# A change to a kernel

A Trainium2 kernel in raw Bass for eight cores. Each change is traced through the code before it is run; then its result is given, and at the end why.

## The inputs

From the reference program:

~~~python
kernel_name = 'mk_adaln_d1_jaxref_1024_99edf8'
def setup_inputs(seed: int = 0):
    np.random.seed(seed)
    _w = jnp.asarray
    def _L0_attn_setup():
        import jax, jax.numpy as jnp
        import numpy as np
        DIM, HEADS, HEAD_DIM, FEAT, WS = (1024, 8, 128, 64, 7)
        B, N = (2, 4096)
        key = jax.random.key(seed)
        k0, k1, k2, k3, k4 = jax.random.split(key, 5)
        x = jax.random.normal(k0, (B, N, DIM), jnp.float32)
        w_qkv = jax.random.normal(k1, (DIM, 3 * DIM), jnp.float32) / np.sqrt(DIM)
        proj = jnp.linalg.qr(jax.random.normal(k2, (HEAD_DIM, FEAT), jnp.float32))[0]
        w_out = jax.random.normal(k3, (DIM, DIM), jnp.float32) / np.sqrt(DIM)
        b_out = jax.random.normal(k4, (DIM,), jnp.float32) * 0.01
        return {'x': x, 'w_qkv': w_qkv, 'proj': proj, 'w_out': w_out, 'b_out': b_out}
    _L0_attn_in = _L0_attn_setup()
    def _L0_ffn_setup():
        import jax, jax.numpy as jnp
        import numpy as np
        EPS = 1e-12
        def rms_norm(t, gamma):
            n = jnp.maximum(jnp.linalg.norm(t, axis=-1, keepdims=True), EPS)
            scale = jnp.sqrt(jnp.asarray(t.shape[-1], t.dtype))
            return t / n * scale * gamma
        key = jax.random.key(seed)
        ks = jax.random.split(key, 4)
        b, s, d = (4, 4096, 1024)
        e, t = (8, 512)
        hidden = 4 * d
        return {'x': jax.random.normal(ks[0], (b, s, d), dtype=jnp.float32), 'gamma_x': jnp.ones((d,), dtype=jnp.float32), 'gamma_slot': jnp.ones((d,), dtype=jnp.float32), 'slot_embeds': jax.random.normal(ks[1], (e, t, d), dtype=jnp.float32), 'w1': jax.random.normal(ks[2], (d, hidden), dtype=jnp.float32) * (1.0 / np.sqrt(d)), 'w2': jax.random.normal(ks[3], (hidden, d), dtype=jnp.float32) * (1.0 / np.sqrt(hidden))}
    _L0_ffn_in = _L0_ffn_setup()
    _L0_c = _w((lambda *s: np.random.randn(*s).astype(np.float32) * 0.05)(8, 1024))
    _L0_wmod = _w((lambda *s: np.random.randn(*s).astype(np.float32) * 0.05)(1024, 6 * 1024) * (1024 ** -0.5))
    _d = {
        "L0_attn_x": _L0_attn_in["x"],
        "L0_attn_w_qkv": _L0_attn_in["w_qkv"],
        "L0_attn_proj": _L0_attn_in["proj"],
        "L0_attn_w_out": _L0_attn_in["w_out"],
        "L0_attn_b_out": _L0_attn_in["b_out"],
        "L0_ffn_gamma_x": _L0_ffn_in["gamma_x"],
        "L0_ffn_gamma_slot": _L0_ffn_in["gamma_slot"],
        "L0_ffn_slot_embeds": _L0_ffn_in["slot_embeds"],
        "L0_ffn_w1": _L0_ffn_in["w1"],
        "L0_ffn_w2": _L0_ffn_in["w2"],
        "L0_c": _L0_c,
        "L0_wmod": _L0_wmod,
    }
    _x0 = _d["L0_attn_x"]
    _d["L0_attn_x"] = jax.random.normal(jax.random.fold_in(jax.random.key(seed), 1), (8, 2048, 1024), dtype=_x0.dtype)
    del _x0
    return _d
~~~

## The kernel

This version passes the check below. Parts that the changes do not touch are left out, as marked.

~~~python
import math
import numpy as np
import ml_dtypes
from contextlib import ExitStack
import concourse.bass as bass
import concourse.mybir as mybir
from concourse.bass_utils import run_bass_kernel_spmd
F32 = mybir.dt.float32
BF16 = mybir.dt.bfloat16
AF = mybir.ActivationFunctionType
ALU = mybir.AluOpType
AX = mybir.AxisListType
N = 2048
D = 1024
NT = N // 128
# ... lines 16 to 19 left out
S = 4096
SC = S // 128
# ... lines 22 to 66 left out
def build():
# ... lines 68 to 92 left out
    dr["L_sp"] = nc.dram_tensor("L_sp", [SC, 128, N], F32, kind="Internal").ap()
# ... lines 94 to 96 left out
    dr["pr_sp"] = nc.dram_tensor("pr_sp", [128, SC * D], BF16, kind="Internal").ap()
# ... lines 98 to 100 left out
    with g:
# ... lines 102 to 107 left out
        def sem(name):
            return g.enter_context(nc.semaphore(name))
# ... lines 110 to 116 left out
        rscale_all = sb("rscale_all", (128, SC), F32)
        ssq_se = sb("ssq_se", (128, SC), F32)
# ... lines 119 to 916 left out
                        phi_exp(s // 4 + 1, 2 * (s % 4) + 1)
                    if 1 <= s <= NA:
                        z_log(s - 1, 0)
                        z_inv(s - 1, 0)
                        z_log(s - 1, 1)
                        z_inv(s - 1, 1)
                    if 0 <= t1 < NT:
                        e.wait_ge(h_ok, t1 + 1)
                        e.activation(trash[:], h_t[t1 % 2], AF.Square, scale=1.0 / 32,
                                     accum_out=qh[:, t1:t1 + 1]).then_inc(sqh_ok, 1)
                    if t2 >= 0:
                        e.wait_ge(x_mm, X_NO[("t", t2)] + 1)
                        e.activation(xn_v[:, :, t2 * 128:(t2 + 1) * 128],
                                     bt2.rearrange("p (j n) -> p j n", n=128), AF.Copy
                                     ).then_inc(x_ev, 1)
                    if 1 <= s < 9:
                        e.wait_ge(sx_in, 16 * s)
                        e.activation(se_x, se_x, AF.Square, scale=1.0 / 32,
                                     accum_out=ssq_se[:, s - 1:s]).then_inc(se_sq, 1)
                    if s == 10:
                        e.wait_ge(se_mx, 1)
                        e.activation(ssq_se[:, 0:8], ssq_se[:, 0:8], AF.Ln, scale=2.0 ** 40
                                     ).then_inc(se_ln, 1)
                        e.wait_ge(se_ln, 1)
                        e.activation(rscale_all[:, 0:8], ssq_se[:, 0:8], AF.Exp, scale=-0.5,
                                     bias=l20_col[:, 0:1]).then_inc(rs_ok, 1)
        g_front.close()
        reg_f = sb("reg_f", (128, 16 * D), BF16)
        reg_a = sb("reg_a", (128, 16 * D), BF16)
        reg_s = sb("reg_s", (128, 2 * DJ * 512), BF16)
        reg_e = sb("reg_e", (128, 2 * N), BF16)
        m_run = sb("m_run", (128, N), F32)
        rm_rep = sb("rm_rep", (128, N), F32)
        nmx = sb("nmx", (128, SC), F32)
        zsum = sb("zsum", (128, SC), F32)
        rz = sb("rz", (128, NT), F32)
        rm_col = sb("rm_col", (128, NT), F32)
        bank = [ps("bank%d" % i, (128, 512), F32) for i in range(8)]
        se_g = [reg_h[:, i * 4096:(i + 1) * 4096] for i in range(2)]
        l_sb = [reg_h[:, 8192 + i * 4096:8192 + (i + 1) * 4096].bitcast(F32) for i in range(2)]
        a_sm = [reg_e[:, i * N:(i + 1) * N] for i in range(2)]
        a_tm = [reg_a[:, i * 8192:(i + 1) * 8192] for i in range(2)]
        sl = [reg_s[:, i * 4096:(i + 1) * 4096] for i in range(2)]
        p_t = [bank[4 + i][:, 0:512].bitcast(BF16) for i in range(2)]
        def w1_at(hc, j):
            r = reg_f if hc < 16 else xn_fm
            c = (hc % 16) * 1024 + j * 128
            return r[:, c:c + 128]
        w2_home = [a_tm[0], a_tm[1], xn_tm[:, 0:8192], xn_tm[:, 8192:16384]]
        def w2_at(hc, half):
            c = (hc % 8) * 1024 + half * 512
            return w2_home[hc // 8][:, c:c + 512]
        def proc_at(sc, half):
            r = reg_f if sc < 16 else xn_fm
            c = (sc % 16) * 1024 + half * 512
            return r[:, c:c + 512]
        p_stage = [reg_e[:, i * 1024:(i + 1) * 1024] for i in range(4)]
        l_ring = ([reg_e[:, 0:4096].bitcast(F32), m_run[:, 0:2048]]
                  + [xn_tm[:, i * 4096:(i + 1) * 4096].bitcast(F32) for i in range(4)]
                  + [reg_a[:, i * 4096:(i + 1) * 4096].bitcast(F32) for i in range(2)])
        w_blk = [reg_s[:, 0:8192], reg_h[:, 0:8192], reg_h[:, 8192:16384]]
        x2_t = [reg_a[:, 8192 + i * 2048:8192 + (i + 1) * 2048].bitcast(F32) for i in range(2)]
        o_t = [reg_a[:, 12288 + i * 2048:12288 + (i + 1) * 2048].bitcast(F32) for i in range(2)]
        z_sl = sb("z_sl", (128, CB), F32)
        gb_rep = sb("gb_rep", (128, D), F32)
        zg_t = reg_a[:, 8192:9216].bitcast(F32)
        gb_w = reg_a[:, 8192:16384]
        gb_silu = reg_s[:, 4096:5120]
        se_st = [rm_rep[:, i * D:(i + 1) * D] for i in range(2)]
        st_in = [sem("st_in%d" % i) for i in range(2)]
        gbw_in = sem("gbw_in")
        gbs_ok = sem("gbs_ok")
        gb_mm = sem("gb_mm")
        gb_ok = sem("gb_ok")
        l_mm = sem("l_mm")
        l_cp = sem("l_cp")
        l_out = [sem("l_out%d" % i) for i in range(2)]
        nm_ok = sem("nm_ok")
        m_ok = sem("m_ok")
        ex_ok = sem("ex_ok")
# ... lines 997 to 1002 stand in the diff
        sl_in = [sem("sl_in%d" % i) for i in range(2)]
        w1_in = [sem("w1_in%d" % i) for i in range(4)]
        w2_in = [sem("w2_in%d" % i) for i in range(4)]
        h_mm = sem("h_mm")
        h_act = sem("h_act")
        p_mm = sem("p_mm")
        p_ev = sem("p_ev")
        pr_out = [sem("pr_out%d" % i) for i in range(4)]
        pr_in = [sem("pr_in%d" % i) for i in range(3)]
        rt_mm = sem("rt_mm")
        rd_ok = sem("rd_ok")
        rb_mm = sem("rb_mm")
        rb_ev = sem("rb_ev")
        lb_in = [sem("lb_in%d" % i) for i in range(8)]
        sub_ok = sem("sub_ok")
        w_ok = sem("w_ok")
        zs_ok = sem("zs_ok")
        z_mm = sem("z_mm")
        rz_ok = sem("rz_ok")
        o_mm = sem("o_mm")
        o_ev = sem("o_ev")
# ... lines 1024 to 1029 stand in the diff
            return n % 2 if n < 4 else 2 + (n - 4) % 6
        def ring_use(n):
            return n // 2 if n < 4 else (n - 4) // 6
        with nc.Block("moe") as blk:
            @blk.sync
            def _(e):
                def load_slots(i):
                    if i >= 10:
# ... lines 1038 to 1043 stand in the diff
                    e.wait_ge(l_cp, 4 * i + 4)
# ... lines 1045 to 1050 stand in the diff
                        e.dma_start(dr["sl_sp"][gq], sl[gq % 2]).then_inc(sl_out[gq % 2], 16)
                e.wait_ge(l_mm, 4 * SC)
                e.wait_ge(w1_cv, 128)
                for k in range(2):
                    e.dma_start(xn_fm[:, k * 8192:(k + 1) * 8192],
                                dr["w1_bf"][:, (k + 2) * 8192:(k + 3) * 8192]
                                ).then_inc(w1_in[k + 2], 16)
                e.wait_ge(w2_cv, 256)
                e.wait_ge(d_mm, 56)
                e.dma_start(w2_home[0], dr["w2_bf"][:, 0:8192]).then_inc(w2_in[0], 16)
                e.wait_ge(d_mm, 64)
                for k in range(1, 4):
                    e.dma_start(w2_home[k], dr["w2_bf"][:, k * 8192:(k + 1) * 8192]
                                ).then_inc(w2_in[k], 16)
                for i in range(2):
                    e.wait_ge(sl_out[i], 16 * 3)
                for k in range(8):
                    if k >= 1 and k + 1 < 8:
                        e.wait_ge(h_mm, HC * k)
                        e.dma_start(sl[(k + 1) % 2], dr["sl_sp"][GO[k + 1]]
                                    ).then_inc(sl_in[(k + 1) % 2], 16)
                    if k == 7:
                        for i in range(4):
                            e.wait_ge(pr_out[i], 16 * 7)
                        e.wait_ge(h_mm, HC * 7 + 16)
                        e.dma_start(reg_f[:], dr["pr_sp"][:, 0:16 * D]).then_inc(pr_in[0], 16)
                        e.wait_ge(h_mm, HC * 8)
                        e.dma_start(xn_fm[:, 0:4 * D], dr["pr_sp"][:, 16 * D:20 * D]
                                    ).then_inc(pr_in[1], 16)
                        e.dma_start(xn_fm[:, 8 * D:16 * D], dr["pr_sp"][:, 24 * D:32 * D]
                                    ).then_inc(pr_in[2], 16)
                    else:
                        for st in range(4):
                            t = 4 * k + st
                            e.wait_ge(p_ev, 2 * t + 2)
                            c = slot_of(k, st) * D
                            e.dma_start(dr["pr_sp"][:, c:c + D], p_stage[st]
                                        ).then_inc(pr_out[st], 16)
                e.wait_ge(p_mm, SC)
                for n in range(4, 4 * CNB):
                    if n >= 10:
                        e.wait_ge(w_ok, n - 5)
                    b, c = n // 4, n % 4
                    e.dma_start(l_ring[ring_at(n)].rearrange("p (s t) -> p s t", t=CB),
                                dr["L_sp"][8 * c:8 * c + 8, :, b * CB:(b + 1) * CB]
                                .rearrange("s p t -> p s t")).then_inc(lb_in[ring_at(n)], 16)
                for half in range(2):
                    e.wait_ge(o_ev, NT + half)
                    e.dma_start(dr["out"][(NT - 1) * 128:NT * 128, half * 512:(half + 1) * 512],
                                o_t[(NT - 1) % 2][:, half * 512:(half + 1) * 512]
                                ).then_inc(last_out, 16)
                e.wait_ge(last_out, 32)
            @blk.gpsimd
            def _(e):
                def cast_w(n):
                    c = (n % 16) * 2048
                    if n < 8:
                        e.dma_start(reg_f[:, c:c + 2048], dr["w1"][:, c:c + 2048]
                                    ).then_inc(w1_in[n // 4], 16)
                    elif n < 16:
                        e.dma_start(dr["w1_bf"][:, c:c + 2048], dr["w1"][:, c:c + 2048]
                                    ).then_inc(w1_cv, 16)
                    else:
                        e.dma_start(dr["w2_bf"][:, c:c + 2048], dr["w2"][:, c:c + 2048]
                                    ).then_inc(w2_cv, 16)
                e.dma_start(gb_w[:, 0:4096], dr["wmod"][5, 0]).then_inc(gbw_in, 16)
                e.dma_start(gb_w[:, 4096:8192], dr["wmod"][5, 1]).then_inc(gbw_in, 16)
                for i in range(SC):
                    e.wait_ge(l_mm, 4 * i + 4)
                    if i % 4 == 3 and i // 4 + 2 < 8:
                        g_ = i // 4 + 2
                        e.dma_start(se_g[g_ % 2], dr["se_t"][g_]).then_inc(se_in[g_ % 2], 16)
                    if 4 <= i < 12:
                        cast_w(i - 4)
                    elif 12 <= i < 20:
                        cast_w(2 * i - 16)
                        cast_w(2 * i - 15)
                    elif 20 <= i < 28:
                        cast_w(i + 4)
                e.wait_ge(rt_mm, 4)
                for i in range(2):
                    e.wait_ge(l_out[i], 16 * (SC // 2))
                for i in range(4):
                    e.wait_ge(pr_out[i], 16 * 7)
                for n in range(4):
                    if n >= 2:
                        e.wait_ge(w_ok, n - 1)
                    e.dma_start(l_ring[n % 2].rearrange("p (s t) -> p s t", t=CB),
                                dr["L_sp"][8 * n:8 * n + 8, :, 0:CB]
                                .rearrange("s p t -> p s t")).then_inc(lb_in[n % 2], 16)
                e.wait_ge(p_mm, SC)
                for i in range(NT):
                    if i >= 2:
                        e.wait_ge(o_ev, i - 1)
                    e.dma_start(x2_t[i % 2], dr["x2_sp"][i * 128:(i + 1) * 128, :]
                                ).then_inc(x2_in[i % 2], 16)
                    if i >= 1:
                        e.wait_ge(o_ev, i)
                        e.dma_start(dr["out"][(i - 1) * 128:i * 128, :], o_t[(i - 1) % 2]
                                    ).then_inc(o_out[(i - 1) % 2], 16)
                for i in range(2):
                    e.wait_ge(o_out[i], 16 * (NT // 2 - i))
            @blk.tensor
            def _(e):
                def logits(i):
                    for nb in range(4):
                        if i >= 1:
                            e.wait_ge(l_cp, 4 * (i - 1) + nb + 1)
                        for j in range(DJ):
                            if i % 4 == 0 and nb == 0:
                                e.wait_ge(se_fold, 8 * (i // 4) + j + 1)
                            c = j * 512 + (i % 4) * 128
                            mm = e.matmul(bank[nb][:, 0:512], se_g[(i // 4) % 2][:, c:c + 128],
                                          xn_fm[:, j * N + nb * 512:j * N + (nb + 1) * 512],
                                          start=(j == 0), stop=(j == DJ - 1))
# ... lines 1166 to 1174 stand in the diff
                                             a_sm[i % 2][:, nt * 128:(nt + 1) * 128], ident_bf[:])
                        tr.then_inc(t_mm, 1)
# ... lines 1177 to 1183 stand in the diff
                        e.wait_ge(gb_ok, n + 1)
                    for nt in range(NT):
                        mm = e.matmul(bank[6 + n % 2][:, 0:512],
                                      xn_tm[:, nt * D + dt * 128:nt * D + (dt + 1) * 128],
                                      a_tm[q % 2][:, nt * 512:(nt + 1) * 512],
                                      start=(nt == 0), stop=(nt == NT - 1))
                    mm.then_inc(d_mm, 1)
                def hidden(k, hc):
                    u = HC * k + hc
                    if k == 0 and hc % 8 == 0:
                        e.wait_ge(w1_in[hc // 8], 64 if hc < 16 else 16)
                    if hc == 0 and k >= 2:
                        e.wait_ge(sl_in[k % 2], 16 * (k // 2))
                    if hc == 0 and k < 2:
                        e.wait_ge(d_ev, 56 + 8 * k)
                    if u < 4:
                        e.wait_ge(l_cp, 4 * SC - 3 + u)
                    else:
                        e.wait_ge(h_act, u - 3)
                    for j in range(DJ):
                        mm = e.matmul(bank[u % 4][:, 0:512], w1_at(hc, j),
                                      sl[k % 2][:, j * 512:(j + 1) * 512],
                                      start=(j == 0), stop=(j == DJ - 1))
                    mm.then_inc(h_mm, 1)
                def expert_out(k, st):
                    t = 4 * k + st
                    if t == 4:
                        e.wait_ge(rb_ev, 4)
# ... lines 1212 to 1218 stand in the diff
                        if st == 0:
                            e.wait_ge(h_act, HC * k + hc + 1)
                        if t == 0 and hc % 8 == 0:
                            e.wait_ge(w2_in[hc // 8], 16)
                        for half in range(2):
                            mm = e.matmul(bank[4 + 2 * (t % 2) + half][:, 0:512],
                                          reg_h[:, hc * 512 + st * 128:hc * 512 + (st + 1) * 128],
                                          w2_at(hc, half), start=(hc == 0), stop=(hc == HC - 1))
                    mm.then_inc(p_mm, 1)
                def max_transpose():
                    e.wait_ge(p_ev, 8)
                    for q in range(4):
                        for t4 in range(4):
                            c = (q * 4 + t4) * 128
                            tr = e.transpose(bank[4 + q][:, t4 * 128:(t4 + 1) * 128],
                                             m_run[:, c:c + 128], ident_f32[:])
                        tr.then_inc(rt_mm, 1)
                def max_spread():
                    for q in range(4):
                        e.wait_ge(rd_ok, q + 1)
                        mm = e.matmul(bank[4 + q][:, 0:512], ones_f32[:, 0:128],
                                      rm_rep[:, q * 512:(q + 1) * 512], start=True, stop=True)
                        mm.then_inc(rb_mm, 1)
                def combine(i):
                    b, ti = i // 2, i % 2
                    if i == 0:
                        for q in range(3):
                            e.wait_ge(pr_in[q], 16)
                    if i >= 3:
                        e.wait_ge(o_ev, i - 2)
                    elif i == 2:
                        e.wait_ge(p_ev, 2 * 31)
                    if i == NT - 1:
                        for half in range(2):
                            for m, s in enumerate(CORD):
                                mm = e.matmul(bank[2 * (i % 3) + half][:, 0:512],
                                              w_blk[b % 3][:, s * CB + ti * 128:
                                                           s * CB + (ti + 1) * 128],
                                              proc_at(s, half), start=(m == 0),
                                              stop=(m == SC - 1))
                            mm.then_inc(o_mm, 1)
                        return
                    for m, s in enumerate(CORD):
                        if ti == 0 and s % 8 == 0:
                            e.wait_ge(w_ok, 4 * b + s // 8 + 1)
                        if i == 0 and m == SC - 4:
                            e.wait_ge(p_ev, 2 * SC)
                        for half in range(2):
                            mm = e.matmul(bank[2 * (i % 3) + half][:, 0:512],
                                          w_blk[b % 3][:, s * CB + ti * 128:s * CB + (ti + 1) * 128],
                                          proc_at(s, half), start=(m == 0), stop=(m == SC - 1))
                    mm.then_inc(o_mm, 1)
                def denom(b):
                    e.wait_ge(zs_ok, b + 1)
                    if b >= 1:
                        e.wait_ge(rz_ok, b)
                    for ti in range(2):
                        mm = e.matmul(bank[6][:, ti:ti + 1], z_sl[:, ti * 128:(ti + 1) * 128],
                                      ones_f32[:, 0:1], start=True, stop=True)
                    mm.then_inc(z_mm, 1)
                def gate_rows():
                    e.wait_ge(gbw_in, 32)
                    e.wait_ge(gbs_ok, 1)
                    for h in range(2):
                        for kk in range(DJ):
                            c = h * 4096 + kk * 512
                            mm = e.matmul(bank[6 + h][:, 0:512],
                                          gb_silu[:, kk * 128:(kk + 1) * 128],
                                          gb_w[:, c:c + 512],
                                          start=(kk == 0), stop=(kk == DJ - 1))
                        mm.then_inc(gb_mm, 1)
                for i in range(SC):
                    logits(i)
                    if i == 4:
                        gate_rows()
                    if i >= 1:
                        to_tokens(i - 1)
                    if i >= 5:
                        dispatch(2 * (i - 5))
                        dispatch(2 * (i - 5) + 1)
                dispatch(54)
                dispatch(55)
                to_tokens(SC - 1)
                for hc in range(4):
                    hidden(0, hc)
                for n in range(56, 64):
                    dispatch(n)
                for hc in range(4, HC):
                    hidden(0, hc)
                for st in range(4):
                    expert_out(0, st)
                for k in range(1, 8):
                    for hc in range(HC):
                        hidden(k, hc)
                        if k == 1 and hc == 7:
                            max_transpose()
                        if k == 1 and hc == 23:
                            max_spread()
                    for st in range(4):
                        expert_out(k, st)
                for b in range(CNB):
                    combine(2 * b)
                    denom(b)
                    combine(2 * b + 1)
            @blk.vector
            def _(e):
                def fold_se(g_):
                    e.wait_ge(se_in[g_ % 2], 16 * (g_ // 2 + 1))
                    for j in range(DJ):
                        e.tensor_scalar(se_g[g_ % 2][:, j * 512:(j + 1) * 512],
                                        se_g[g_ % 2][:, j * 512:(j + 1) * 512],
                                        gprod_col[:, j:j + 1], None, ALU.mult).then_inc(se_fold, 1)
                def neg_max(i):
                    e.wait_ge(l_cp, 4 * i + 4)
                    e.tensor_reduce(nmx[:, i:i + 1], l_sb[i % 2], AX.X, ALU.max, negate=True
                                    ).then_inc(nm_ok, 1)
                def keep_max(i):
                    if i == 0:
                        e.tensor_copy(m_run[:], l_sb[0]).then_inc(m_ok, 1)
                    else:
                        e.tensor_tensor(m_run[:], m_run[:], l_sb[i % 2], ALU.max).then_inc(m_ok, 1)
                def normalize(i):
                    e.wait_ge(ex_ok, i + 1)
                    e.reciprocal(zsum[:, i:i + 1], zsum[:, i:i + 1])
                    e.drain()
                    e.tensor_scalar(a_sm[i % 2], a_sm[i % 2], zsum[:, i:i + 1], None, ALU.mult
                                    ).then_inc(nrm_ok, 1)
                def ev_tokens(i):
# ... lines 1347 to 1354 stand in the diff
                            p_t[pk].rearrange("p (n s) -> p n s", s=128)).then_inc(t_ev, 1)
                def ev_slots(n):
                    q, dt = n // 8, n % 8
                    e.wait_ge(d_mm, n + 1)
                    if dt == 0 and q >= 2:
                        e.wait_ge(sl_out[q % 2], 16 * (q // 2))
                    e.tensor_scalar(sl[q % 2][:, dt * 512:(dt + 1) * 512], bank[6 + n % 2][:, 0:512],
                                    gx_col[:, dt:dt + 1], None, ALU.mult).then_inc(d_ev, 1)
                def ev_expert(k, st):
                    t = 4 * k + st
                    e.wait_ge(p_mm, t + 1)
                    if k < 7 and k >= 1:
                        e.wait_ge(pr_out[st], 16 * k)
                    for half in range(2):
                        dst = (p_stage[st][:, half * 512:(half + 1) * 512] if k < 7
                               else proc_at(slot_of(k, st), half))
                        e.tensor_tensor(dst, bank[4 + 2 * (t % 2) + half][:, 0:512],
                                        gb_rep[:, half * 512:(half + 1) * 512], ALU.mult
                                        ).then_inc(p_ev, 1)
                def shift(n):
                    b = n // 4
                    e.wait_ge(lb_in[ring_at(n)], 16 * (ring_use(n) + 1))
                    lv = l_ring[ring_at(n)].rearrange("p (s t) -> p s t", t=CB)
                    e.tensor_tensor(lv, lv, rm_rep[:, b * CB:(b + 1) * CB].unsqueeze(1)
                                    .broadcast_to([128, 8, CB]), ALU.subtract).then_inc(sub_ok, 1)
                def denom_sum(b):
                    e.wait_ge(w_ok, 4 * b + 4)
                    if b >= 1:
                        e.wait_ge(z_mm, b)
                    e.tensor_reduce(z_sl[:], w_blk[b % 3].rearrange("p (s t) -> p t s", t=CB),
                                    AX.X, ALU.add).then_inc(zs_ok, 1)
                def denom_rcp(b):
                    e.wait_ge(z_mm, b + 1)
                    e.reciprocal(rz[:, 2 * b:2 * b + 2], bank[6][:, 0:2]).then_inc(rz_ok, 1)
                    e.drain()
                def ev_out(i):
                    e.wait_ge(o_mm, i + 1)
                    e.wait_ge(x2_in[i % 2], 16 * (i // 2 + 1))
                    if i >= 2:
                        e.wait_ge(o_out[i % 2], 16 * (i // 2))
                    for half in range(2):
                        if i == NT - 1 and half == 1:
                            e.wait_ge(o_mm, NT + 1)
                        ev = e.scalar_tensor_tensor(
                            o_t[i % 2][:, half * 512:(half + 1) * 512],
                            bank[2 * (i % 3) + half][:, 0:512], rz[:, i:i + 1],
                            x2_t[i % 2][:, half * 512:(half + 1) * 512], ALU.mult, ALU.add)
                        if half == 1 or i == NT - 1:
                            ev.then_inc(o_ev, 1)
                def gate(h):
                    gm = zg_t[:]
                    gh = gb_rep[:, h * 512:(h + 1) * 512]
                    e.wait_ge(gb_mm, 2)
                    e.tensor_scalar(gm, bank[6 + h][:, 0:512], -1.0, None, ALU.mult)
                    e.drain()
                    e.scalar_tensor_tensor(gm, gm, 0.25, bank[6 + h][:, 0:512], ALU.max, ALU.max)
                    e.drain()
                    e.scalar_tensor_tensor(gh, bank[6 + h][:, 0:512], 0.0, gm,
                                           ALU.is_ge, ALU.mult)
                    e.drain()
                    e.scalar_tensor_tensor(gh, gh, 2.0, gm, ALU.mult, ALU.subtract
                                           ).then_inc(gb_ok, 1)
                def floor_ssq(q):
                    e.wait_ge(se_sq, 4 * q + 4)
                    e.tensor_scalar(ssq_se[:, 4 * q:4 * q + 4], ssq_se[:, 4 * q:4 * q + 4],
                                    QTINY, None, ALU.max).then_inc(se_mx, 1)
                e.tensor_copy(gb_silu.rearrange("p (k o) -> p k o", o=128),
                              silu_bf[:].unsqueeze(2).broadcast_to([128, DJ, 128])
                              ).then_inc(gbs_ok, 1)
                for i in range(SC):
                    neg_max(i)
                    if i >= 1:
                        ev_tokens(i - 1)
                    keep_max(i)
                    normalize(i)
                    if i >= 5:
                        ev_slots(2 * (i - 5))
                        ev_slots(2 * (i - 5) + 1)
                    if i == 4:
                        gate(0)
                        e.drain()
                        gate(1)
                        e.drain()
                    if i % 4 == 2 and i // 4 + 1 < 8:
                        fold_se(i // 4 + 1)
                    if i % 4 == 3 and i // 4 + 2 < 8:
                        floor_ssq(i // 4 + 2)
                ev_slots(54)
                ev_slots(55)
                ev_tokens(SC - 1)
                for n in range(56, 64):
                    ev_slots(n)
                for st in range(4):
                    ev_expert(0, st)
                for q in range(4):
                    e.wait_ge(rt_mm, q + 1)
                    e.tensor_reduce(rm_col[:, 4 * q:4 * q + 4],
                                    bank[4 + q][:, 0:512].rearrange("p (t s) -> p t s", s=128),
                                    AX.X, ALU.max)
                e.drain()
                for nt in range(NT):
                    dg = e.tensor_scalar(rm_rep[:, nt * 128:(nt + 1) * 128], ident_f32[:],
                                         rm_col[:, nt:nt + 1], None, ALU.mult)
                    if nt % 4 == 3:
                        dg.then_inc(rd_ok, 1)
                for q in range(4):
                    e.wait_ge(rb_mm, q + 1)
                    e.tensor_copy(rm_rep[:, q * 512:(q + 1) * 512], bank[4 + q][:, 0:512]
                                  ).then_inc(rb_ev, 1)
                for k in range(1, 7):
                    for st in range(4):
                        ev_expert(k, st)
                e.drain()
                shift(0)
                shift(1)
                ev_expert(7, 0)
                shift(2)
                shift(3)
                ev_expert(7, 1)
                ev_expert(7, 2)
                denom_sum(0)
                ev_expert(7, 3)
                for b in range(CNB):
                    if b + 1 < CNB:
                        for c in range(4):
                            shift(4 * (b + 1) + c)
                    denom_rcp(b)
                    ev_out(2 * b)
                    if b + 1 < CNB:
                        denom_sum(b + 1)
                    ev_out(2 * b + 1)
            @blk.scalar
            def _(e):
                def copy_logits(i):
                    if i >= 2:
                        e.wait_ge(l_out[i % 2], 16 * (i // 2))
                        e.wait_ge(m_ok, i - 1)
                    for nb in range(4):
                        e.wait_ge(l_mm, 4 * i + nb + 1)
                        e.activation(l_sb[i % 2][:, nb * 512:(nb + 1) * 512], bank[nb][:, 0:512],
                                     AF.Copy, scale=rscale_all[:, i:i + 1]).then_inc(l_cp, 1)
# ... lines 1496 to 1502 stand in the diff
                    e.wait_ge(st_in[i % 2], 16 * ((i - 8) // 2 + 1))
                    e.activation(se_st[i % 2], se_st[i % 2], AF.Square, scale=1.0 / 32,
                                 accum_out=ssq_se[:, i:i + 1]).then_inc(se_sq, 1)
                def slot_roots(q):
                    c = ssq_se[:, 4 * q:4 * q + 4]
                    e.wait_ge(se_mx, q)
                    e.activation(c, c, AF.Ln, scale=2.0 ** 40).then_inc(se_ln, 1)
                    e.wait_ge(se_ln, q)
                    e.activation(rscale_all[:, 4 * q:4 * q + 4], c, AF.Exp, scale=-0.5,
                                 bias=l20_col[:, 0:1]).then_inc(rs_ok, 1)
                for i in range(SC):
                    if i % 4 == 0:
                        e.wait_ge(rs_ok, max(1, i // 4))
                    copy_logits(i)
                    exp_logits(i)
                    if i + 8 < SC:
                        square_slots(i + 8)
                    if i % 4 == 3 and i // 4 + 2 < 8:
                        slot_roots(i // 4 + 2)
                e.preload_act_table_set("gelu_and_others")
                for k in range(8):
                    for hc in range(HC):
                        u = HC * k + hc
                        if k == 0 and hc == 16:
                            e.wait_ge(m_ok, SC)
                            for i in range(2):
                                e.wait_ge(l_out[i], 16 * (SC // 2))
                        e.wait_ge(h_mm, u + 1)
                        e.activation(reg_h[:, hc * 512:(hc + 1) * 512], bank[u % 4][:, 0:512],
                                     AF.Gelu).then_inc(h_act, 1)
                e.preload_act_table_set("natural_log_exp_and_others")
                for n in range(4 * CNB):
                    b, c = n // 4, n % 4
                    e.wait_ge(sub_ok, n + 1)
                    if c == 0 and b in (1, 2):
                        e.wait_ge(p_mm, SC)
                    if c == 0 and b >= 3:
                        e.wait_ge(o_mm, 2 * (b - 2))
                        e.wait_ge(zs_ok, b - 2)
                    e.activation(w_blk[b % 3][:, c * 2048:(c + 1) * 2048], l_ring[ring_at(n)],
                                 AF.Exp).then_inc(w_ok, 1)
    return nc
_CACHE = {}
def _consts():
    ident = np.eye(128)
    ones = np.ones((128, 128))
    jl = np.arange(128)[:, None]
    nl = np.arange(QT)[None, :]
    masks = [np.abs(jl + ks(i) - nl - qs(i)) <= 3 for i in (0, 1, NA - 1)]
    return {
        "ident_bf": ident.astype(BF), "ident_f32": ident.astype(np.float32),
        "ones_bf": ones.astype(BF), "ones_f32": ones.astype(np.float32),
        "mask": np.concatenate(masks, axis=1).astype(np.float32),
    }
def make_in_maps(inputs):
    x = np.ascontiguousarray(np.asarray(inputs["L0_attn_x"], np.float32))
    c = np.asarray(inputs["L0_c"], np.float32)
    w_qkv = np.asarray(inputs["L0_attn_w_qkv"], np.float32)
    def rows_first(w):
        return np.ascontiguousarray(
            np.asarray(w, np.float32).reshape(DJ, 128, D).transpose(1, 0, 2).reshape(128, DJ * D))
    def heads_first(w):
        return np.ascontiguousarray(
            w.reshape(DJ, 128, H, 128).transpose(3, 0, 2, 1).reshape(128, DJ * D))
    base = {
        "wv": rows_first(w_qkv[:, 2 * D:3 * D]),
        "wkT": heads_first(w_qkv[:, D:2 * D]),
        "wqT": heads_first(w_qkv[:, 0:D]),
        "proj": np.ascontiguousarray(inputs["L0_attn_proj"], dtype=np.float32),
        "w_out": rows_first(inputs["L0_attn_w_out"]),
        "b_out": np.tile(np.asarray(inputs["L0_attn_b_out"], np.float32).reshape(1, D), (128, 1)),
        "gx_col": np.ascontiguousarray(
            np.asarray(inputs["L0_ffn_gamma_x"], np.float32).reshape(DJ, 128).T),
        "gs_col": np.ascontiguousarray(
            np.asarray(inputs["L0_ffn_gamma_slot"], np.float32).reshape(DJ, 128).T),
        "slot_embeds": np.ascontiguousarray(
            np.asarray(inputs["L0_ffn_slot_embeds"], np.float32).reshape(S, D)),
        "se_t": np.ascontiguousarray(
            np.asarray(inputs["L0_ffn_slot_embeds"], np.float32).reshape(8, 512, DJ, 128)
            .transpose(0, 3, 2, 1).reshape(8, 128, DJ * 512)),
# ... lines 1583 to 1606 left out
~~~

## The check

Each version is built for the chip and then run in the instruction-level simulator with its race detector on. The run must end, and the outputs must be finite and agree with the reference within bounds. A version can fail by a data race, a semaphore race, a deadlock, NaN or inf, wrong values, a read of memory that it has not written, or a refusal by the build. The simulator fills memory that was never written with NaN and refuses most reads of bytes that still belong to an earlier tile.

## Change 1, to the kernel above

~~~diff
--- before.py
+++ after.py
@@ -997,6 +997,7 @@
         nrm_ok = sem("nrm_ok")
         t_mm = sem("t_mm")
         t_ev = sem("t_ev")
+        td_in = [sem("td_in%d" % i) for i in range(2)]
         d_mm = sem("d_mm")
         d_ev = sem("d_ev")
         sl_out = [sem("sl_out%d" % i) for i in range(2)]
@@ -1024,6 +1025,12 @@
         x2_in = [sem("x2_in%d" % i) for i in range(2)]
         o_out = [sem("o_out%d" % i) for i in range(2)]
         last_out = sem("last_out")
+        def by_dma(i):
+            return 4 <= i < SC - 1
+        def tm_count(i):
+            return sum(1 if by_dma(k) else 2 for k in range(i + 1))
+        def td_count(i):
+            return 128 * sum(1 for k in range(i % 2, i + 1, 2) if by_dma(k))
         def slot_of(k, st):
             return 4 * GO[k] + st
         def ring_at(n):
@@ -1038,6 +1045,16 @@
                         e.wait_ge(se_sq, i - 1)
                     e.dma_start(se_st[i % 2], dr["slot_embeds"][i * 128:(i + 1) * 128, :]
                                 ).then_inc(st_in[i % 2], 16)
+                def turn_tokens(i):
+                    q, s4 = i // 4, i % 4
+                    e.wait_ge(nrm_ok, i + 1)
+                    if s4 == 0 and q >= 2:
+                        e.wait_ge(d_mm, 8 * (q - 1))
+                    for nt in range(8, NT):
+                        c = nt * 512 + s4 * 128
+                        e.dma_start_transpose(a_tm[q % 2][:, c:c + 128],
+                                              a_sm[i % 2][:, nt * 128:(nt + 1) * 128]
+                                              ).then_inc(td_in[i % 2], 16)
                 load_slots(8)
                 load_slots(9)
                 for i in range(SC):
@@ -1045,6 +1062,8 @@
                     e.dma_start(dr["L_sp"][i], l_sb[i % 2]).then_inc(l_out[i % 2], 16)
                     if 1 <= i and i + 9 < SC:
                         load_slots(i + 9)
+                    if i >= 1 and by_dma(i - 1):
+                        turn_tokens(i - 1)
                     if i >= 9 and (i - 9) % 4 == 0:
                         gq = (i - 9) // 4
                         e.wait_ge(d_ev, 8 * gq + 8)
@@ -1166,9 +1185,9 @@
                         mm.then_inc(l_mm, 1)
                 def to_tokens(i):
                     e.wait_ge(nrm_ok, i + 1)
-                    for pk in range(2):
+                    for pk in range(1 if by_dma(i) else 2):
                         if i >= 1:
-                            e.wait_ge(t_ev, 2 * (i - 1) + pk + 1)
+                            e.wait_ge(t_ev, tm_count(i - 1))
                         for t8 in range(8):
                             nt = pk * 8 + t8
                             tr = e.transpose(p_t[pk][:, t8 * 128:(t8 + 1) * 128],
@@ -1177,7 +1196,10 @@
                 def dispatch(n):
                     q, dt = n // 8, n % 8
                     if dt == 0:
-                        e.wait_ge(t_ev, 2 * (4 * q + 4))
+                        e.wait_ge(t_ev, tm_count(4 * q + 3))
+                        for k in (4 * q + 2, 4 * q + 3):
+                            if td_count(k) > 0:
+                                e.wait_ge(td_in[k % 2], td_count(k))
                     if n >= 2:
                         e.wait_ge(d_ev, n - 1)
                     else:
@@ -1212,7 +1234,7 @@
                     if t >= 2:
                         e.wait_ge(p_ev, 2 * (t - 1))
                     elif t == 0:
-                        e.wait_ge(t_ev, 2 * SC)
+                        e.wait_ge(t_ev, tm_count(SC - 1))
                     else:
                         e.wait_ge(d_ev, 64)
                     for hc in range(HC):
@@ -1347,8 +1369,8 @@
                     q, s4 = i // 4, i % 4
                     if s4 == 0 and q >= 2:
                         e.wait_ge(d_mm, 8 * (q - 1))
-                    for pk in range(2):
-                        e.wait_ge(t_mm, 2 * i + pk + 1)
+                    for pk in range(1 if by_dma(i) else 2):
+                        e.wait_ge(t_mm, (tm_count(i - 1) if i >= 1 else 0) + pk + 1)
                         e.tensor_copy(
                             a_tm[q % 2].rearrange("p (n s) -> p n s", s=512)
                             [:, pk * 8:(pk + 1) * 8, s4 * 128:(s4 + 1) * 128],
@@ -1496,7 +1518,9 @@
                 def exp_logits(i):
                     e.wait_ge(nm_ok, i + 1)
                     if i >= 2:
-                        e.wait_ge(t_mm, 2 * (i - 1))
+                        e.wait_ge(t_mm, tm_count(i - 2))
+                        if td_count(i - 2) > 0:
+                            e.wait_ge(td_in[i % 2], td_count(i - 2))
                     e.activation(a_sm[i % 2], l_sb[i % 2], AF.Exp, bias=nmx[:, i:i + 1],
                                  accum_out=zsum[:, i:i + 1]).then_inc(ex_ok, 1)
                 def square_slots(i):
~~~

### Trace

1. The hunks, in order.
- New semaphores `td_in[0..1]`.
- New helpers: `by_dma(i)` is true for 4..30. `tm_count` is the running count of PE transpose groups. `td_count` is 128 per DMA-turned tile of the same parity.
- `turn_tokens(i)` on the sync engine: eight `dma_start_transpose` from `a_sm[i%2]` (in `reg_e`) to `a_tm[q%2]` (in `reg_a`), token blocks 8..15. Sync calls it for `i - 1` at iteration i.
- `to_tokens`: one PE group instead of two when `by_dma`; its `t_ev` wait changes.
- `dispatch`: `t_ev` and new `td_in` waits.
- `expert_out`: the `t_ev` total changes.
- `ev_tokens`: one group and new `t_mm` values.
- `exp_logits`: new `t_mm` value and a `td_in` wait.

2. Operands of the new transfer. Source `a_sm[i % 2][:, nt*128:(nt+1)*128]` is BF16 [128,128] with slots on partitions. Destination `a_tm[q % 2][:, c:c + 128]` with `c = nt*512 + s4*128` is BF16 [128,128] in SBUF. The Trainium skill's DMA page asks for issue from SP or ACT, a 2-byte dtype, partitions in multiples of 16 and 32-byte alignment. Issue is from sync, and offsets step by 256 bytes. Block nt=8, s4=0 begins at column 4096; nt=15, s4=3 ends at 15*512+384+128=8192. `dispatch` reads `nt*512:(nt+1)*512` with tokens on partitions, so the orientation and place match.

3. Is there a second transposing stream? That page warns that two streams in flight corrupt both silently. In the printed block only sync transposes by DMA; gpsimd issues plain and casting copies, scalar issues none. The front's lines are left out, so its own DMAs cannot be checked here.

4. PE group counts. `tm_count(3)`=8, `tm_count(4)`=9, `tm_count(7)`=12, `tm_count(30)`=8+27=35, `tm_count(31)`=37. `tr.then_inc(t_mm, 1)` fires per group, and `ev_tokens` copies each group with one `t_ev`. For i=4 the copy waits `t_mm` 9; for i=31 it waits 36 and 37. `expert_out` at t=0 waits 37, which is exactly the total reached.

5. Reuse of `p_t`. `to_tokens(i)` waits `t_ev >= tm_count(i-1)`, so every earlier copy out of banks 4 and 5 has finished. For i=31 both groups wait 35, and bank 5 was last copied at i=3. Does the stricter wait block? `to_tokens(i)` already needs `nrm_ok` i+1, which comes after `ev_tokens(i-1)` in the vector stream. It adds no new dependency.

6. Counts of `td_in`. One tile gives 8*16=128. Even tiles 4..30 number 14, so 1792; odd tiles 5..29 number 13, so 1664. `td_count(3)`=0, so `exp_logits(5)` skips the wait; `exp_logits(6)` waits 128 on `td_in[0]`, and `exp_logits(31)` waits 1664 on `td_in[1]`.
Can increments from tile i+2 satisfy a wait meant for tile i while tile i is partial? `turn_tokens(i+2)` waits `nrm_ok` i+3, which follows `exp_logits(i+2)`, and that waits for all of tile i. The two batches never overlap on one semaphore. Every wait value is a full batch total.

7. Reads and rewrites of `a_sm`. The DMA waits `nrm_ok >= i+1`, after `normalize(i)` wrote the tile. The next writer is `exp_logits(i+2)`, which waits `t_mm` for PE readers and `td_in` for DMA readers. After tile 31 the area becomes `p_stage`. `dispatch(56)` waits 1792 and 1664 before its matmuls, and `ev_expert(0,0)` follows a later `p_mm`. So all DMA reads are finished first.

8. Readers of `a_tm`. `dispatch(8q)` waits both parities up to 4q+2 and 4q+3. For q=1 those are 256 and 256, covering tiles 4..7. For q=7, tile 31 is not turned by DMA; `tm_count(31)`=37 covers its two copies. Each parity total also includes tiles 4q and 4q+1.

9. Writers over old readers of `a_tm`. At s4=0 with q>=2, sync waits `d_mm >= 8*(q-1)`, the last dispatch of group q-2. For i=8 that is 8. Later s4 values follow in the same sequencer. The vector half writes blocks 0..7 only, so the two writers use disjoint bytes. The later reload of `w2_home[0]` waits `d_mm` 56, and `w2_home[1]` waits 64; those dispatches waited for the turned data.

10. First use of `a_tm[1]`: it shares bytes with `gb_w`, and q=1 has no `d_mm` wait. `turn_tokens(4)` writes within `reg_a` columns 12288..16383, which `gate_rows` reads as `gb_w[:, 4096:8192]`. Can the DMA arrive early, since `normalize(4)` precedes `gate(0)`? Vector iteration 4 runs `ev_tokens(3)` before `normalize(4)`. That copy waits `t_mm` 7 and 8, from `to_tokens(3)`, which the tensor stream issues after `gate_rows()`. The skill's TensorE page states that matmuls complete in program order. Hence `nrm_ok`=5 implies the gate matmuls are finished, and those had waited `gbw_in` 32.
The remaining tenant is `zg_t`, columns 8192..8703 or at most 9215. The DMA starts at 12288, and the vector engine's own block 0..7 copy comes after `gate(1)`. The overlap is closed by that chain rather than by a direct wait.

11. Deadlock on sync. At sync iteration i the store of `l_sb` and `load_slots(i+9)` precede `turn_tokens(i-1)`. The latter needs `normalize(i-1)`, which needs `to_tokens(i-2)` in tensor iteration i-1; neither needs a later sync instruction. `exp_logits(i)` needs `turn_tokens(i-2)` from sync iteration i-1. Ahead of it stand `l_cp` 4i and `se_sq` from scalar iteration i-2, both earlier.
For q=2, `d_mm` 8 comes from `dispatch(7)` in tensor iteration 8, while sync is in iteration 9. `dispatch(8)` at tensor iteration 9 waits for tile 7, issued in sync iteration 8. The `d_ev` wait at sync iteration 9 comes after `turn_tokens(8)` and is fed by vector iteration 8. At the end, tile 30 is turned in sync iteration 31 before `dispatch(56)`. No cycle appears.

12. Weighing. Counts, bytes and order agree at the first, middle and last trips. The riskiest new access is the DMA into `a_tm[1]` at i=4 over `gb_w`, closed by `e.wait_ge(nrm_ok, i + 1)` through `ev_tokens(3)` and the PE order. What remains is whether the builder takes an SBUF-source `dma_start_transpose`; no printed constraint forbids it. The forecast is that the version passes.

Verdict before the run: it passes the check (chance of passing: 81 in 100).

### Result

The version passed the check. It also gave the right result on a Trainium2 chip.

## Why change 1 passed

A near version failed with a semaphore race:

~~~text
SemaphoreRace: Activation (I-14117) waits for semaphore $205 td_in >= 128, which can be met by SP (I-4008) (incremented it to 16), SP (I-4009) (incremented it to 32), SP (I-4010) (incremented it to 48), SP (I-4011) (incremented it to 64), SP (I-4012) (incremented it to 80), SP (I-4013) (incremented it to 96), SP (I-4014) (incremented it to 112), SP (I-4015) (incremented it to 128) and also by SP (I-4010) (incremented it to 48), SP (I-4011) (incremented it to 64), SP (I-4012) (incremented it to 80), SP (I-4013) (incremented it to 96), SP (I-4014) (incremented it to 112), SP (I-4015) (incremented it to 128), SP (I-4021) (incremented it to 144), SP (I-4022) (incremented it to 160): on hardware  [cut]
~~~

From that version to this one:

~~~diff
--- before.py
+++ after.py
@@ -998,5 +998,5 @@
         t_mm = sem("t_mm")
         t_ev = sem("t_ev")
-        td_in = sem("td_in")
+        td_in = [sem("td_in%d" % i) for i in range(2)]
         d_mm = sem("d_mm")
         d_ev = sem("d_ev")
@@ -1031,5 +1031,5 @@
             return sum(1 if by_dma(k) else 2 for k in range(i + 1))
         def td_count(i):
-            return 128 * sum(1 for k in range(i + 1) if by_dma(k))
+            return 128 * sum(1 for k in range(i % 2, i + 1, 2) if by_dma(k))
         def slot_of(k, st):
             return 4 * GO[k] + st
@@ -1055,5 +1055,5 @@
                         e.dma_start_transpose(a_tm[q % 2][:, c:c + 128],
                                               a_sm[i % 2][:, nt * 128:(nt + 1) * 128]
-                                              ).then_inc(td_in, 16)
+                                              ).then_inc(td_in[i % 2], 16)
                 load_slots(8)
                 load_slots(9)
@@ -1198,6 +1198,7 @@
                     if dt == 0:
                         e.wait_ge(t_ev, tm_count(4 * q + 3))
-                        if td_count(4 * q + 3) > 0:
-                            e.wait_ge(td_in, td_count(4 * q + 3))
+                        for k in (4 * q + 2, 4 * q + 3):
+                            if td_count(k) > 0:
+                                e.wait_ge(td_in[k % 2], td_count(k))
                     if n >= 2:
                         e.wait_ge(d_ev, n - 1)
@@ -1520,5 +1521,5 @@
                         e.wait_ge(t_mm, tm_count(i - 2))
                         if td_count(i - 2) > 0:
-                            e.wait_ge(td_in, td_count(i - 2))
+                            e.wait_ge(td_in[i % 2], td_count(i - 2))
                     e.activation(a_sm[i % 2], l_sb[i % 2], AF.Exp, bias=nmx[:, i:i + 1],
                                  accum_out=zsum[:, i:i + 1]).then_inc(ex_ok, 1)
~~~

The fragile place is the completion count of the DMA transposes. Each tile adds 8 × 16 = 128, and `turn_tokens(5)` waits only for `nrm_ok` 6. Tile 5's transposes can therefore be in flight while tile 4's are unfinished.

In the near version both tiles increment one `td_in`. The message shows the result: the Activation wait for `td_in >= 128`, which is `exp_logits(6)` by its count `td_count(4)`, can be met by I-4008 to I-4015. It can also be met by I-4010 to I-4015 plus I-4021 and I-4022. The second set omits I-4008 and I-4009. The first eight increments of `td_in` come from `turn_tokens(4)`, so these two are tile 4's transposes, and they could still be reading `a_sm[0]`.

Here `then_inc(td_in[i % 2], 16)` separates neighbouring tiles. Tiles of one parity are ordered by code: `turn_tokens(6)` waits `nrm_ok` 7, which follows `exp_logits(6)`, and that has waited `td_in[0] >= 128`. Every wait is then a whole-batch total that only one set of increments can reach. `dispatch` waits on both parities, for example 256 and 256 at q=1.

The deciding rule, in the Trainium skill's DMA page and the message alike, is that DMAs in flight together on one semaphore can fill each other's count.

The trace in hindsight. Step 6 decided it: it asked whether another tile's increments could meet the wait and closed that through `nrm_ok` and `exp_logits`; its counts 1792 and 1664 recount correctly. Step 12 named the `gb_w` overlap as the riskiest access, but the near run shows the count was the fragile place.

Step 9 is false in "The vector half writes blocks 0..7 only": tiles 0..3 and 31 still take two groups, so their second copy writes blocks 8..15. Tile 31 uses s4=3 while tiles 28..30 use s4 0..2, so the bytes stay disjoint.

Step 3 rested on left-out front lines. The pass settles step 12's builder doubt about an SBUF source, and the chip run gave the right result.

To carry over. When PE work moves to DMAs issued for alternating buffers, check whether the next buffer's DMAs are ordered after the previous batch's wait or after the increments that it counts; if after neither, a wait that counts one batch alone needs the two on separate semaphores, with same-semaphore batches ordered in one of these ways.
